# A change to a kernel

A Trainium2 kernel in raw Bass. Each change is traced through the code before it is run; then its result is given, and at the end why.

## The inputs

From the reference program:

~~~python
kernel_name = 'mk_conv_preact_d1_conv_nchw384_946706'
_drawn_inputs = setup_inputs
def setup_inputs(seed: int = 0):
    np.random.seed(seed)
    _w = jnp.asarray
    def _rec_inputs():
        import jax
        import jax.numpy as jnp
        _gk = jax.random.key(seed)
        x = -4.65e-05 + 0.9999 * jax.random.normal(jax.random.fold_in(_gk, 1), (32, 384, 64, 64), jnp.float32)
        return x
    x = _rec_inputs()
    def _L0_conv_setup():
        import jax, jax.numpy as jnp
        from jax import lax
        import numpy as np
        H, W = (64, 64)
        K = 5
        SIGMA = 0.5
        CHAN_PER_POS = 8
        INIT_STRIDE = 16
        BATCH = 32
        def _num_offsets(h, w, s):
            ny = (h - s) // s * 2 + 1
            nx = (w - s) // s * 2 + 1
            return (ny, nx, ny * nx - 1)
        def _displace(x, off_int):
            _, _, _, h, w = x.shape
            def shift_one(xp, dxy):
                dx, dy = (dxy[0], dxy[1])
                ys = jnp.arange(h) - dy
                xs = jnp.arange(w) - dx
                ym = (ys >= 0) & (ys < h)
                xm = (xs >= 0) & (xs < w)
                ysc = jnp.clip(ys, 0, h - 1)
                xsc = jnp.clip(xs, 0, w - 1)
                out = xp[:, :, ysc][:, :, :, xsc]
                return out * (ym[:, None] & xm[None, :]).astype(xp.dtype)
            return jax.vmap(shift_one, in_axes=(1, 0), out_axes=1)(x, off_int)
        key = jax.random.key(seed)
        k1, k2 = jax.random.split(key)
        ny, nx, npos = _num_offsets(H, W, INIT_STRIDE)
        C = npos * CHAN_PER_POS
        x = jax.random.normal(k1, (BATCH, C, H, W), dtype=jnp.float32)
        offs = []
        for ih in range(-(ny // 2), ny // 2 + 1):
            for iw in range(-(nx // 2), nx // 2 + 1):
                if ih == 0 and iw == 0:
                    continue
                offs.append([iw * INIT_STRIDE, ih * INIT_STRIDE])
        offset = jnp.asarray(np.array(offs, dtype=np.float32))
        offset = offset + jax.random.uniform(k2, offset.shape, dtype=jnp.float32, minval=-0.4, maxval=0.4)
        return {'x': x, 'offset': offset}
    _L0_conv_all = _L0_conv_setup()
    _L0_conv_in = {k: v for k, v in _L0_conv_all.items() if k in ('offset', )}
    del _L0_conv_all
    return {
        "x": x,
        "L0_conv_offset": _L0_conv_in["offset"],
    }
def setup_inputs(seed=0):
    import zlib
    import numpy as np
    out = dict(_drawn_inputs(seed))
    spreads = {}
    factors = {}
    for name, (base, spread) in spreads.items():
        noise = np.random.default_rng([zlib.crc32(name.encode()), seed]).standard_normal(out[name].shape)
        drawn = base * np.exp(spread * noise) if base else spread * noise
        out[name] = jnp.asarray(drawn.astype(out[name].dtype))
    for name, factor in factors.items():
        out[name] = (out[name] * factor).astype(out[name].dtype)
    return out
~~~

## The kernel

This version passes the check below.

~~~python
import concourse.bass as bass
from concourse import mybir
from contextlib import ExitStack
F32 = mybir.dt.float32
F16 = mybir.dt.float16
I32 = mybir.dt.int32
ALU = mybir.AluOpType
ACT = mybir.ActivationFunctionType
AX = mybir.AxisListType
BATCH, CH, HW = 32, 384, 64
P = 128
POSITIONS = 48
B = 2
LANES = 4
R = 4
BLOCKS = HW // R
SUPER = 24
NSUPER = CH // SUPER
Q = SUPER // LANES
POS = 3
QP = Q // POS
GROUPS = 2
QG = Q // GROUPS
ROW = R * HW
STEP = Q * ROW
HALF = QG * ROW
CHUNK = HALF // 2
STEPS = BATCH // B
TOTAL = NSUPER * STEPS
SLOTS = 16
QUAD = 4
AHEAD = 10
DRAIN = 3
KINDS = R + 1
TAPS = 5
EPS = 1e-5
ROUND = 12582912.0
FAR = 200.0
def displaced_conv(nc: bass.Bass, x: bass.AP, offset: bass.AP, out: bass.AP):
    def tiled(a):
        return a.rearrange("(m b) (s q a) (h r) w -> m b s (a h) q (r w)", b=B, s=NSUPER, q=Q, a=LANES, r=R)
    x_t, out_t = tiled(x), tiled(out)
    off_row = offset.rearrange("(o p) k -> o (p k)", o=1)
    with ExitStack() as ctx:
        def sb(name, shape, dt=F32):
            return ctx.enter_context(nc.sbuf_tensor(name, shape, dt))
        def sem(name):
            return ctx.enter_context(nc.semaphore(name))
        xin = sb("xin", [P, SLOTS, Q, ROW])
        norm = sb("norm", [P, 2, R, Q * HW])
        norm_hi = sb("norm_hi", [P, 2, R, Q * HW], F16)
        norm_lo = sb("norm_lo", [P, 2, R, Q * HW], F16)
        y = sb("y", [P, 2, POS, R, LANES, 32])
        stats = sb("stats", [P, 4, 2, 2 * GROUPS, 6])
        both = sb("both", [P, 2, QUAD * GROUPS, 3])
        mean_sq = sb("mean_sq", [P, 2, QUAD * GROUPS])
        minus_mean = sb("minus_mean", [P, 2, QUAD * GROUPS])
        inner = sb("inner", [P, 2, QUAD * GROUPS])
        spread = sb("spread", [P, 2, QUAD * GROUPS])
        var = sb("var", [P, 2, QUAD * GROUPS])
        rstd = sb("rstd", [P, 2, QUAD * GROUPS])
        bias = sb("bias", [P, 2, QUAD * GROUPS])
        mhalf = sb("mhalf", [P, QUAD * GROUPS])
        ones = sb("ones", [P, P])
        next_hi = sb("next_hi", [P, POS, R, P], F16)
        next_lo = sb("next_lo", [P, POS, R, P], F16)
        ay_hi = sb("ay_hi", [P, POS, R, P], F16)
        ay_lo = sb("ay_lo", [P, POS, R, P], F16)
        ax = sb("ax", [P, POS, HW])
        lane_i = sb("lane_i", [P, 1], I32)
        lane = sb("lane", [P, 1])
        half_lane = sb("half_lane", [P, 1])
        low_a = sb("low_a", [P, 1])
        low = sb("low", [P, 1])
        image = sb("image", [P, 1])
        same = sb("same", [P, B])
        back = sb("back", [P, 1])
        column_i = sb("column_i", [P, P // B, B], I32)
        column = sb("column", [P, P // B, B])
        grid_i = sb("grid_i", [P, KINDS, HW], I32)
        grid = sb("grid", [P, KINDS, HW])
        src_i = sb("src_i", [P, KINDS], I32)
        src = sb("src", [P, KINDS])
        off = sb("off", [P, POSITIONS, 2])
        offc = sb("offc", [P, POSITIONS, 2])
        rnd_a = sb("rnd_a", [P, POSITIONS, 2])
        rnd = sb("rnd", [P, POSITIONS, 2])
        sub = sb("sub", [P, POSITIONS, 2])
        tap = sb("tap", [P, TAPS, POSITIONS * 2])
        tap_sq = sb("tap_sq", [P, TAPS, POSITIONS * 2])
        tap_e = sb("tap_e", [P, TAPS, POSITIONS * 2])
        tap_sum = sb("tap_sum", [P, POSITIONS, 2])
        tap_inv = sb("tap_inv", [P, POSITIONS, 2])
        shift5 = sb("shift5", [P, POSITIONS, KINDS])
        sub5 = sb("sub5", [P, POSITIONS, KINDS])
        inv5 = sb("inv5", [P, POSITIONS, KINDS])
        place5 = sb("place5", [P, POSITIONS, KINDS])
        ok_lo = sb("ok_lo", [P, POSITIONS, KINDS])
        ok_hi = sb("ok_hi", [P, POSITIONS, KINDS])
        valid5 = sb("valid5", [P, POSITIONS, KINDS])
        gain5 = sb("gain5", [P, POSITIONS, KINDS])
        t_int = sb("t_int", [P, POS, KINDS, HW])
        t_full = sb("t_full", [P, POS, KINDS, HW])
        t_isq = sb("t_isq", [P, POS, KINDS, HW])
        t_fsq = sb("t_fsq", [P, POS, KINDS, HW])
        t_exp = sb("t_exp", [P, POS, KINDS, HW])
        t_msk = sb("t_msk", [P, POS, KINDS, HW])
        t_val = sb("t_val", [P, POS, KINDS, HW])
        t_hi = sb("t_hi", [P, POS, R, HW], F16)
        t_lo = sb("t_lo", [P, POS, R, HW], F16)
        yp = ctx.enter_context(nc.psum_tensor("yp", [P, LANES, 512], F32))
        xp = ctx.enter_context(nc.psum_tensor("xp", [P, 4, 2, R * HW], F32))
        loaded = [sem(f"loaded{i}") for i in range(SLOTS)]
        stored = [sem(f"stored{i}") for i in range(SLOTS)]
        off_loaded = sem("off_loaded")
        bn_done = sem("bn_done")
        stats_ready = sem("stats_ready")
        stat_summed = sem("stat_summed")
        sums_ready = sem("sums_ready")
        small = sem("small")
        coef_ready = sem("coef_ready")
        norm_ready = sem("norm_ready")
        hi0_ready = sem("hi0_ready")
        hi1_ready = sem("hi1_ready")
        lo_ready = sem("lo_ready")
        y_done = sem("y_done")
        y_ready = sem("y_ready")
        x_done = sem("x_done")
        result_ready = sem("result_ready")
        consts = sem("consts")
        filled = sem("filled")
        shifts = sem("shifts")
        prep = sem("prep")
        taps_sq = sem("taps_sq")
        taps_exp = sem("taps_exp")
        dist_ready = sem("dist_ready")
        sq_ready = sem("sq_ready")
        exp_ready = sem("exp_ready")
        made = sem("made")
        t_hi_ready = sem("t_hi_ready")
        t_lo_ready = sem("t_lo_ready")
        next_hi_ready = sem("next_hi_ready")
        next_lo_ready = sem("next_lo_ready")
        mats_ready = sem("mats_ready")
        ax_ready = sem("ax_ready")
        block = ctx.enter_context(nc.Block())
        SMALLS = 6
        MADES = 2
        MATS = 2
        IOTAS = 2 * LANES + 1 + LANES + 2 * 2
        FILLS = 2
        ADDS = 2
        def run(step):
            def superblock(c, head=False, tail=False):
                for s in range(STEPS):
                    step(c, s, head, tail)
            superblock(0, head=True)
            with nc_engine[0].Fori(1, NSUPER - 1) as c:
                superblock(c)
            superblock(NSUPER - 1, tail=True)
        nc_engine = [None]
        @block.sync
        def _(sync):
            sync.dma_start(off[:, :, :], off_row.to_broadcast([P, 2 * POSITIONS])).then_inc(off_loaded, 16)
            def load(c, s):
                for b in range(B):
                    sync.dma_start(xin[b:P:B, s], x_t[s, b, c]).then_inc(loaded[s], 16)
            def store(c, s):
                for b in range(B):
                    sync.dma_start(out_t[s, b, c], xin[b:P:B, s]).then_inc(stored[s], 16)
            def body(c, head=False, tail=False):
                for s in range(STEPS):
                    sync.wait_ge(result_ready, ADDS * (STEPS * c + s + 2))
                    store(c, s)
                    back_s = (s - DRAIN) % SLOTS
                    if s >= DRAIN and not tail:
                        sync.wait_ge(stored[back_s], 16 * B * (c + 1))
                        load(c + 1, back_s)
                    if s < DRAIN and not head:
                        sync.wait_ge(stored[back_s], 16 * B * c)
                        load(c, back_s)
            for s in range(SLOTS):
                load(0, s)
            body(0, head=True)
            with sync.Fori(1, NSUPER - 1) as c:
                body(c)
            body(NSUPER - 1, tail=True)
            for s in range(SLOTS):
                sync.wait_ge(stored[s], 16 * B * NSUPER)
        @block.gpsimd
        def _(pool):
            nc_engine[0] = pool
            for a in range(LANES):
                rows = slice(32 * a, 32 * a + 32)
                pool.iota(grid_i[rows, 0:R, :], pattern=[[1, R], [-1, R], [-R, BLOCKS]], base=0,
                          channel_multiplier=R // B).then_inc(consts, 1)
                pool.iota(src_i[rows, 0:R], pattern=[[1, R]], base=0, channel_multiplier=R // B).then_inc(consts, 1)
                pool.iota(lane_i[rows], pattern=[[0, 1]], base=0, channel_multiplier=1).then_inc(consts, 1)
            pool.wait_ge(consts, 3 * LANES)
            pool.iota(column_i[:], pattern=[[0, P // B], [1, B]], base=0, channel_multiplier=0).then_inc(consts, 1)
            pool.wait_ge(consts, 3 * LANES + 1)
            for q in range(QP):
                rows = slice(64 * q, 64 * q + 64)
                pool.iota(grid_i[rows, R:KINDS, :], pattern=[[0, 1], [-1, HW]], base=0,
                          channel_multiplier=1).then_inc(consts, 1)
                pool.iota(src_i[rows, R:KINDS], pattern=[[0, 1]], base=0, channel_multiplier=1).then_inc(consts, 1)
            pool.wait_ge(consts, IOTAS)
            pool.memset(mhalf[:, :], -0.5).then_inc(filled, 1)
            def distances(c):
                if c is 0:
                    pool.wait_ge(shifts, 1)
                else:
                    pool.wait_ge(mats_ready, MATS * c)
                at = bass.ds(POS * c, POS)
                pool.tensor_tensor(t_int[:], grid[:, None, :, :].to_broadcast([P, POS, KINDS, HW]),
                                   shift5[:, at, :].unsqueeze(3).to_broadcast([P, POS, KINDS, HW]),
                                   ALU.add).then_inc(dist_ready, 1)
                pool.wait_ge(dist_ready, 2 * c + 1)
                pool.tensor_tensor(t_full[:], t_int[:],
                                   sub5[:, at, :].unsqueeze(3).to_broadcast([P, POS, KINDS, HW]),
                                   ALU.add).then_inc(dist_ready, 1)
            def low_matrices(c):
                pool.wait_ge(t_hi_ready, c + 1)
                pool.tensor_tensor(t_lo[:], t_val[:, :, 0:R], t_hi[:], ALU.subtract).then_inc(t_lo_ready, 1)
            def square_means(pair, j):
                pool.wait_ge(bn_done, 2 * GROUPS * 2 * (pair + 1))
                means = stats[:, j].rearrange("p t g s -> p (t g) s")
                pool.tensor_tensor(means[:, :, 0:6:3], means[:, :, 1:6:3], means[:, :, 1:6:3],
                                   ALU.mult).then_inc(stats_ready, 1)
            def coefficients(quad, v):
                mean = both[:, v, :, 1]
                pool.wait_ge(sums_ready, 2 * (quad + 1))
                pool.tensor_tensor(mean_sq[:, v], mean, mean, ALU.mult).then_inc(small, 1)
                pool.tensor_scalar(minus_mean[:, v], mean, -1.0, 0.0, ALU.mult, ALU.add).then_inc(small, 1)
                pool.tensor_scalar(inner[:, v], both[:, v, :, 2], 2.0 / CHUNK, EPS, ALU.mult,
                                   ALU.add).then_inc(small, 1)
                pool.wait_ge(small, SMALLS * quad + 3)
                pool.tensor_tensor(spread[:, v], inner[:, v], both[:, v, :, 0], ALU.add).then_inc(small, 1)
                pool.wait_ge(small, SMALLS * quad + 4)
                pool.tensor_tensor(var[:, v], spread[:, v], mean_sq[:, v], ALU.subtract).then_inc(small, 1)
                pool.wait_ge(small, SMALLS * quad + 5)
                pool.tensor_tensor(rstd[:, v], var[:, v], mhalf[:, :], ALU.pow).then_inc(small, 1)
                pool.wait_ge(small, SMALLS * quad + 6)
                pool.tensor_tensor(bias[:, v], minus_mean[:, v], rstd[:, v], ALU.mult).then_inc(coef_ready, 1)
            def low_part(t, v, g, first=False):
                if g == 0:
                    pool.wait_ge(hi0_ready, t + 1)
                    if not first:
                        pool.wait_ge(y_done, t - 1)
                else:
                    pool.wait_ge(hi1_ready, t + 1)
                    pool.wait_ge(norm_ready, GROUPS * (t + 1))
                cols = slice(QG * HW * g, QG * HW * (g + 1))
                pool.tensor_tensor(norm_lo[:, v, :, cols], norm[:, v, :, cols], norm_hi[:, v, :, cols],
                                   ALU.subtract).then_inc(lo_ready, 1)
            distances(0)
            square_means(0, 0)
            square_means(1, 1)
            coefficients(0, 0)
            low_matrices(0)
            square_means(2, 2)
            square_means(3, 3)
            for g in range(GROUPS):
                low_part(0, 0, g, first=True)
            def step(c, s, head, tail):
                t, quad = STEPS * c + s, QUAD * c + s // QUAD
                more = not (tail and s == STEPS - 1)
                for g in range(GROUPS):
                    if more:
                        low_part(t + 1, (s + 1) % 2, g, first=head and s == 0)
                if s % QUAD == 1 and not (tail and s // QUAD + 1 >= STEPS // QUAD):
                    coefficients(quad + 1, (s // QUAD + 1) % 2)
                if s % 2 == 0 and not (tail and s // 2 + 4 >= STEPS // 2):
                    square_means(STEPS // 2 * c + s // 2 + 4, s // 2 % 4)
                if not tail:
                    if s == 3:
                        distances(c + 1)
                    if s == 8:
                        low_matrices(c + 1)
            run(step)
        @block.vector
        def _(dve):
            nc_engine[0] = dve
            n = [0]
            def own(ins):
                n[0] += 1
                ins.then_inc(prep, 1)
            def settle():
                dve.wait_ge(prep, n[0])
            def tsc(o, i, s1, s2, op0, op1):
                own(nc.vector.tensor_scalar(o, i, s1, s2, op0, op1))
            def shift_and_fraction():
                dve.wait_ge(consts, IOTAS)
                own(nc.vector.tensor_copy(lane[:], lane_i[:]))
                own(nc.vector.tensor_copy(column[:], column_i[:]))
                own(nc.vector.tensor_copy(grid[:], grid_i[:]))
                own(nc.vector.tensor_copy(src[:], src_i[:]))
                settle()
                tsc(half_lane[:], lane[:], 0.5, -0.25, ALU.mult, ALU.add)
                settle()
                tsc(low_a[:], half_lane[:], ROUND, 0.0, ALU.add, ALU.add)
                settle()
                tsc(low[:], low_a[:], -ROUND, 0.0, ALU.add, ALU.add)
                settle()
                own(nc.vector.scalar_tensor_tensor(out=image[:], in0=low[:], scalar=-2.0, in1=lane[:],
                                                   op0=ALU.mult, op1=ALU.add))
                settle()
                own(nc.vector.tensor_copy(same[:, 1:2], image[:]))
                tsc(same[:, 0:1], image[:], -1.0, 1.0, ALU.mult, ALU.add)
                tsc(back[:], image[:], -float(R // B), 0.0, ALU.mult, ALU.add)
                settle()
                nc.vector.tensor_scalar(ones[:].rearrange("p (n b) -> p n b", b=B), column[:], image[:, 0:1],
                                        1.0 / 256, ALU.is_equal, ALU.mult).then_inc(filled, 1)
                tsc(grid[:, 0:R], grid[:, 0:R], back[:, 0:1], 0.0, ALU.add, ALU.add)
                tsc(src[:, 0:R], src[:, 0:R], back[:, 0:1], 0.0, ALU.add, ALU.add)
                dve.wait_ge(off_loaded, 16)
                tsc(offc[:], off[:], FAR, -FAR, ALU.min, ALU.max)
                settle()
                tsc(rnd_a[:], offc[:], ROUND, 0.0, ALU.add, ALU.add)
                settle()
                tsc(rnd[:], rnd_a[:], -ROUND, 0.0, ALU.add, ALU.add)
                settle()
                own(nc.vector.tensor_tensor(sub[:], offc[:], rnd[:], ALU.subtract))
                for kind in range(KINDS):
                    own(nc.vector.tensor_copy(shift5[:, :, kind], rnd[:, :, 1 if kind < R else 0]))
                settle()
                for kind in range(KINDS):
                    own(nc.vector.tensor_copy(sub5[:, :, kind], sub[:, :, 1 if kind < R else 0]))
                for k in range(TAPS):
                    tsc(tap[:, k, :], sub[:].rearrange("p n k -> p (n k)"), float(k - TAPS // 2), 0.0, ALU.add, ALU.add)
                settle()
                nc.vector.engine_nop().then_inc(shifts, 1)
                nc.vector.engine_nop().then_inc(taps_sq, 1)
            def all_gains():
                own(nc.vector.tensor_tensor(place5[:], shift5[:],
                                            src[:, None, :].to_broadcast([P, POSITIONS, KINDS]), ALU.add))
                settle()
                tsc(ok_lo[:], place5[:], 0.0, 0.0, ALU.is_ge, ALU.add)
                tsc(ok_hi[:], place5[:], float(HW - 1), 0.0, ALU.is_le, ALU.add)
                dve.wait_ge(taps_exp, 1)
                own(nc.vector.tensor_reduce(tap_sum[:].rearrange("p n k -> p (n k)"),
                                            tap_e[:].rearrange("p t m -> p m t"), AX.X, ALU.add))
                settle()
                own(nc.vector.reciprocal(tap_inv[:], tap_sum[:]))
                own(nc.vector.tensor_tensor(valid5[:], ok_lo[:], ok_hi[:], ALU.mult))
                settle()
                for kind in range(KINDS):
                    own(nc.vector.tensor_copy(inv5[:, :, kind], tap_inv[:, :, 1 if kind < R else 0]))
                settle()
                own(nc.vector.tensor_tensor(gain5[:], valid5[:], inv5[:], ALU.mult))
                settle()
            def values(c):
                dve.wait_ge(exp_ready, c + 1)
                if c is not 0:
                    dve.wait_ge(ax_ready, c)
                nc.vector.scalar_tensor_tensor(out=t_msk[:].rearrange("p a k w -> p (a k w)"),
                                               in0=t_isq[:].rearrange("p a k w -> p (a k w)"), scalar=4.0,
                                               in1=t_exp[:].rearrange("p a k w -> p (a k w)"),
                                               op0=ALU.is_le, op1=ALU.mult).then_inc(made, 1)
                dve.wait_ge(made, MADES * c + 1)
                nc.vector.tensor_tensor(t_val[:], t_msk[:],
                                        gain5[:, bass.ds(POS * c, POS), :].unsqueeze(3).to_broadcast([P, POS, KINDS, HW]),
                                        ALU.mult).then_inc(made, 1)
            def fill_low(c):
                dve.wait_ge(t_lo_ready, c + 1)
                if c is not 0:
                    dve.wait_ge(mats_ready, MATS * c)
                for b in range(B):
                    nc.vector.tensor_scalar(next_lo[:].rearrange("p n r (m b) -> p (n r m) b", b=B)[:, :, b],
                                            t_lo[:].rearrange("p n r m -> p (n r m)"), same[:, b:b + 1], 0.0,
                                            ALU.mult, ALU.add).then_inc(next_lo_ready, 1)
            def swap_rows(c):
                if c is not 0:
                    dve.wait_ge(y_done, STEPS * c)
                dve.wait_ge(next_lo_ready, B * (c + 1))
                nc.vector.tensor_copy(ay_lo[:], next_lo[:]).then_inc(mats_ready, 1)
                dve.wait_ge(next_hi_ready, B * (c + 1))
                nc.vector.tensor_copy(ay_hi[:], next_hi[:]).then_inc(mats_ready, 1)
            def swap_columns(c):
                dve.wait_ge(made, MADES * (c + 1))
                if c is not 0:
                    dve.wait_ge(x_done, ADDS * STEPS * c)
                nc.vector.tensor_copy(ax[:], t_val[:, :, R, :]).then_inc(ax_ready, 1)
            def statistics(c, s, t, g, pair=None):
                if g == 0:
                    dve.wait_ge(loaded[s], 16 * B * (c + 1))
                if pair is not None:
                    dve.wait_ge(stat_summed, pair - 3)
                for h in range(2):
                    nc.vector.bn_stats(stats[:, s // 2 % 4, s % 2, 2 * g + h, :],
                                       xin[:, s, QG * g:QG * (g + 1)].rearrange("p q f -> p (q f)")
                                       [:, CHUNK * h:CHUNK * (h + 1)]).then_inc(bn_done, 1)
            def sums(pair, j):
                n = 2 * GROUPS
                dve.wait_ge(stat_summed, pair + 1)
                nc.vector.tensor_reduce(both[:, j // 2, n * (j % 2):n * (j % 2 + 1)],
                                        xp[:, 3, 1, 0:n * 12].rearrange("p (n e f) -> p n f e", e=4, f=3),
                                        AX.X, ALU.add).then_inc(sums_ready, 1)
            def high_part(t, v, quad, cv, i, first=False):
                dve.wait_ge(coef_ready, quad + 1)
                if not first:
                    dve.wait_ge(y_done, t - 1)
                    dve.wait_ge(lo_ready, GROUPS * (t - 1))
                col = GROUPS * i + 1
                cols = slice(QG * HW, 2 * QG * HW)
                nc.vector.tensor_scalar(norm_hi[:, v, :, cols].rearrange("p r (q w) -> p q r w", w=HW),
                                        xin[:, t_slot[0], QG:].rearrange("p q (r w) -> p q r w", w=HW),
                                        rstd[:, cv, col:col + 1], bias[:, cv, col:col + 1],
                                        ALU.mult, ALU.add).then_inc(hi1_ready, 1)
            t_slot = [0]
            def add_x(t, s, part):
                dve.wait_ge(x_done, ADDS * t + part + 1)
                if part == 0:
                    at = xin[:, s, 0:4, :].rearrange("p (k h) f -> p h k f", h=QP)
                    nc.vector.tensor_tensor(at, xp[:, 0:2], at, ALU.add).then_inc(result_ready, 1)
                else:
                    at = xin[:, s, 4:6, :]
                    nc.vector.tensor_tensor(at, xp[:, 2:4, 0], at, ALU.add).then_inc(result_ready, 1)
            shift_and_fraction()
            for s in range(QUAD):
                for g in range(GROUPS):
                    statistics(0, s, s, g)
            sums(0, 0)
            sums(1, 1)
            all_gains()
            values(0)
            swap_columns(0)
            fill_low(0)
            swap_rows(0)
            for s in range(QUAD, 2 * QUAD):
                for g in range(GROUPS):
                    statistics(0, s, s, g)
            t_slot[0] = 0
            high_part(0, 0, 0, 0, 0, first=True)
            for s in range(2 * QUAD, AHEAD):
                for g in range(GROUPS):
                    statistics(0, s, s, g, pair=4 if g == 0 and s == 2 * QUAD else None)
            sums(2, 2)
            sums(3, 3)
            nc.vector.engine_nop().then_inc(result_ready, ADDS)
            def step(c, s, head, tail):
                t, quad = STEPS * c + s, QUAD * c + s // QUAD
                start = head and s == 0
                far = (s + AHEAD) % STEPS
                c_far = c + (s + AHEAD) // STEPS
                more = not (tail and s + AHEAD >= STEPS)
                s_old = (s - 1) % SLOTS
                if not (tail and s == STEPS - 1):
                    nxt = (s + 1) % STEPS
                    t_slot[0] = nxt
                    high_part(t + 1, nxt % 2, QUAD * c + (s + 1) // QUAD, nxt // QUAD % 2, nxt % QUAD, start)
                if more:
                    statistics(c_far, far, t + AHEAD, 0, STEPS // 2 * c + (s + AHEAD) // 2 if far % 2 == 0 else None)
                if s == STEPS - 1 and not tail:
                    swap_rows(c + 1)
                if s % 2 == 1 and not (tail and s // 2 + 4 >= STEPS // 2):
                    sums(STEPS // 2 * c + s // 2 + 4, s // 2 % 4)
                if not start:
                    add_x(t - 1, s_old, 0)
                if more:
                    statistics(c_far, far, t + AHEAD, 1)
                if not start:
                    add_x(t - 1, s_old, 1)
                if s == 0 and not head:
                    swap_columns(c)
                if not tail:
                    if s == 6:
                        values(c + 1)
                    if s == 10:
                        fill_low(c + 1)
            run(step)
            for part in range(ADDS):
                add_x(TOTAL - 1, STEPS - 1, part)
        @block.scalar
        def _(act):
            nc_engine[0] = act
            act.wait_ge(taps_sq, 1)
            nc.scalar.activation(tap_sq[:], tap[:], ACT.Square).then_inc(taps_sq, 1)
            act.wait_ge(taps_sq, 2)
            nc.scalar.activation(tap_e[:], tap_sq[:], ACT.Exp, scale=-2.0).then_inc(taps_exp, 1)
            def squares(c):
                act.wait_ge(dist_ready, 2 * c + 2)
                nc.scalar.activation(t_isq[:], t_int[:], ACT.Square).then_inc(sq_ready, 1)
                nc.scalar.activation(t_fsq[:], t_full[:], ACT.Square).then_inc(sq_ready, 1)
                act.wait_ge(sq_ready, 2 * c + 2)
                nc.scalar.activation(t_exp[:], t_fsq[:], ACT.Exp, scale=-2.0).then_inc(exp_ready, 1)
            def high_matrices(c):
                act.wait_ge(made, MADES * (c + 1))
                nc.scalar.activation(t_hi[:], t_val[:, :, 0:R], ACT.Copy).then_inc(t_hi_ready, 1)
            def fill_high(c, part):
                if part == 0:
                    act.wait_ge(t_hi_ready, c + 1)
                    if c is not 0:
                        act.wait_ge(mats_ready, MATS * c)
                nc.scalar.activation(next_hi[:].rearrange("p n r (m b) -> p (n r m) b", b=B)[:, :, part],
                                     t_hi[:].rearrange("p n r m -> p (n r m)"), ACT.Identity,
                                     scale=same[:, part:part + 1]).then_inc(next_hi_ready, 1)
            def normalise(t, s, quad, g, first):
                if g == 0:
                    act.wait_ge(coef_ready, quad + 1)
                    if not first:
                        act.wait_ge(lo_ready, GROUPS * (t - 1))
                cv, col = s // QUAD % 2, GROUPS * (s % QUAD) + g
                cols = slice(QG * HW * g, QG * HW * (g + 1))
                nc.scalar.activation(norm[:, s % 2, :, cols].rearrange("p r (q w) -> p q r w", w=HW),
                                     xin[:, s, QG * g:QG * (g + 1)].rearrange("p q (r w) -> p q r w", w=HW),
                                     ACT.Identity, bias=bias[:, cv, col:col + 1],
                                     scale=rstd[:, cv, col:col + 1]).then_inc(norm_ready, 1)
            def high_part(t, s, first):
                act.wait_ge(norm_ready, GROUPS * t + 1)
                if not first:
                    act.wait_ge(y_done, t - 1)
                cols = slice(0, QG * HW)
                nc.scalar.activation(norm_hi[:, s % 2, :, cols], norm[:, s % 2, :, cols],
                                     ACT.Copy).then_inc(hi0_ready, 1)
            def copy_y(t, v, first):
                act.wait_ge(y_done, t + 1)
                if not first:
                    act.wait_ge(x_done, ADDS * (t - 1))
                nc.scalar.activation(y[:, v].rearrange("p k r a m -> p a (k r) m"),
                                     yp[:, :, 0:POS * P].rearrange("p a (n m) -> p a n m", m=32),
                                     ACT.Copy).then_inc(y_ready, 1)
            squares(0)
            high_matrices(0)
            act.wait_ge(filled, FILLS)
            for part in range(B):
                fill_high(0, part)
            normalise(0, 0, 0, 0, True)
            high_part(0, 0, True)
            normalise(0, 0, 0, 1, True)
            def step(c, s, head, tail):
                t = STEPS * c + s
                start = head and s == 0
                nxt = (s + 1) % STEPS
                q_next = QUAD * c + (s + 1) // QUAD
                if not (tail and s == STEPS - 1):
                    normalise(t + 1, nxt, q_next, 0, start)
                    high_part(t + 1, nxt, start)
                    normalise(t + 1, nxt, q_next, 1, start)
                copy_y(t, s % 2, head and s <= 1)
                if not tail:
                    if s == 4:
                        squares(c + 1)
                    if s == 7:
                        high_matrices(c + 1)
                    if 9 <= s < 9 + B:
                        fill_high(c + 1, s - 9)
            run(step)
        @block.tensor
        def _(pe):
            def sum_stats(pair, j, t=None):
                pe.wait_ge(stats_ready, pair + 1)
                if t is not None:
                    pe.wait_ge(result_ready, ADDS * (t + 1))
                if pair is not 0:
                    pe.wait_ge(sums_ready, pair)
                nc.tensor.matmul(xp[:, 3, 1, 0:2 * GROUPS * 12], ones[:, :],
                                 stats[:, bass.ds(j, 1)].rearrange("p v t g s -> p (v t g s)"),
                                 start=True, stop=True).then_inc(stat_summed, 1)
            def y_products(t, v, first=False):
                pe.wait_ge(lo_ready, GROUPS * (t + 1))
                if not first:
                    pe.wait_ge(y_ready, t)
                for k in range(POS):
                    pairs = [(w, m, r) for r in range(R)
                             for w, m in ((norm_hi, ay_hi), (norm_hi, ay_lo), (norm_lo, ay_hi))]
                    for n, (w, m, r) in enumerate(pairs):
                        for a in range(LANES):
                            rows = slice(32 * a, 32 * a + 32)
                            last = nc.tensor.matmul(yp[:, a, P * k:P * (k + 1)], w[rows, v, r, P * k:P * (k + 1)],
                                                    m[rows, k, r, :], start=(n == 0), stop=(n == len(pairs) - 1))
                last.then_inc(y_done, 1)
            def x_products(t, v, pair=None):
                pe.wait_ge(y_ready, t + 1)
                pe.wait_ge(result_ready, ADDS * t + 1)
                for k in range(POS):
                    if k == 2:
                        pe.wait_ge(result_ready, ADDS * (t + 1))
                        if pair is not None:
                            pe.wait_ge(sums_ready, pair + 1)
                    for r in range(R):
                        for h in range(2):
                            rows = slice(64 * h, 64 * h + 64)
                            last = nc.tensor.matmul(xp[:, 2 * (k // 2) + h, k % 2, HW * r:HW * (r + 1)],
                                                    y[rows, v, k, r].rearrange("p a m -> p (a m)"), ax[rows, k],
                                                    start=True, stop=True)
                    if k > 0:
                        last.then_inc(x_done, 1)
            def two_steps(c, i, j, first=False, more=True):
                t = STEPS * c + 2 * i
                pair = STEPS // 2 * c + i + 4 if more else None
                pe.wait_ge(mats_ready, MATS * (c + 1))
                y_products(t, 0, first)
                if not first:
                    x_products(t - 1, 1)
                y_products(t + 1, 1)
                if more:
                    sum_stats(pair, j, t)
                pe.wait_ge(ax_ready, c + 1)
                x_products(t, 0, pair)
            pe.wait_ge(filled, FILLS)
            sum_stats(0, 0)
            for j in range(1, 4):
                sum_stats(j, j)
            two_steps(0, 0, 0, first=True)
            with pe.Fori(1, 4) as j:
                two_steps(0, j, j)
            with pe.Fori(0, 4) as j:
                two_steps(0, j + 4, j)
            with pe.Fori(1, NSUPER - 1) as c:
                with pe.Fori(0, 2) as h:
                    with pe.Fori(0, 4) as j:
                        two_steps(c, 4 * h + j, j)
            with pe.Fori(0, 4) as j:
                two_steps(NSUPER - 1, j, j)
            with pe.Fori(0, 4) as j:
                two_steps(NSUPER - 1, j + 4, j, more=False)
            x_products(TOTAL - 1, 1)
_INS = ["x", "L0_conv_offset"]
def kernel(**inputs):
    import numpy as _np
    import concourse.bacc as _bacc
    from concourse import mybir as _mybir
    from concourse.bass_utils import run_bass_kernel_spmd as _run
    nc = _bacc.Bacc("TRN2", target_bir_lowering=False, num_devices=1)
    arrays, args = {}, []
    for name in _INS:
        a = _np.ascontiguousarray(inputs[name])
        arrays[f"in_{name}_dram"] = a
        args.append(nc.dram_tensor(f"in_{name}_dram", a.shape, _mybir.dt.from_np(a.dtype), kind="ExternalInput").ap())
    args.append(nc.dram_tensor("out_dram", (BATCH, CH, HW, HW), F32, kind="ExternalOutput").ap())
    displaced_conv(nc, *args)
    r = _run(nc, [arrays], core_ids=[0])
    return r.results[0]["out_dram"]
~~~

## The check

Each version is built for the chip and then run in the instruction-level simulator with its race detector on. The run must end, and the outputs must be finite and agree with the reference within bounds. A version can fail by a data race, a semaphore race, a deadlock, NaN or inf, wrong values, a read of memory that it has not written, or a refusal by the build. The simulator fills memory that was never written with NaN and refuses most reads of bytes that still belong to an earlier tile. The race detector takes semaphore waits and drains, with what follows from them, as order. Queue order serves between TensorE's matmuls and transposes, except in the row-tile case below; on another engine it does not order a compute instruction's write after an earlier compute instruction's read, whatever the distance. It also counts as data races, when nothing orders them, two engines on one PSUM bank and 32-partition quadrant, reads included; two matmuls from different row tiles of one tiling mode into one bank and quadrant; and two Pool instructions in which different Q7 cores both read or both write the same 16 partitions, the cores being counted from each operand's start partition. A wait on an engine's compute instruction covers its earlier compute instructions. Most reads of SBUF or PSUM bytes last written under another tensor's name are refused, padding included.

## Change 1, to the kernel above

~~~diff
--- before.py
+++ after.py
@@ -265,13 +265,13 @@
             def step(c, s, head, tail):
                 t, quad = STEPS * c + s, QUAD * c + s // QUAD
                 more = not (tail and s == STEPS - 1)
+                if s % 2 == 0 and not (tail and s // 2 + 4 >= STEPS // 2):
+                    square_means(STEPS // 2 * c + s // 2 + 4, s // 2 % 4)
                 for g in range(GROUPS):
                     if more:
                         low_part(t + 1, (s + 1) % 2, g, first=head and s == 0)
                 if s % QUAD == 1 and not (tail and s // QUAD + 1 >= STEPS // QUAD):
                     coefficients(quad + 1, (s // QUAD + 1) % 2)
-                if s % 2 == 0 and not (tail and s // 2 + 4 >= STEPS // 2):
-                    square_means(STEPS // 2 * c + s // 2 + 4, s // 2 % 4)
                 if not tail:
                     if s == 3:
                         distances(c + 1)
@@ -410,7 +410,7 @@
             t_slot = [0]
             def add_x(t, s, part):
                 dve.wait_ge(x_done, ADDS * t + part + 1)
-                if part == 0:
+                if part == 1:
                     at = xin[:, s, 0:4, :].rearrange("p (k h) f -> p h k f", h=QP)
                     nc.vector.tensor_tensor(at, xp[:, 0:2], at, ALU.add).then_inc(result_ready, 1)
                 else:
@@ -453,8 +453,6 @@
                     statistics(c_far, far, t + AHEAD, 0, STEPS // 2 * c + (s + AHEAD) // 2 if far % 2 == 0 else None)
                 if s == STEPS - 1 and not tail:
                     swap_rows(c + 1)
-                if s % 2 == 1 and not (tail and s // 2 + 4 >= STEPS // 2):
-                    sums(STEPS // 2 * c + s // 2 + 4, s // 2 % 4)
                 if not start:
                     add_x(t - 1, s_old, 0)
                 if more:
@@ -463,6 +461,8 @@
                     add_x(t - 1, s_old, 1)
                 if s == 0 and not head:
                     swap_columns(c)
+                if s % 2 == 0 and not (tail and s // 2 + 4 >= STEPS // 2):
+                    sums(STEPS // 2 * c + s // 2 + 4, s // 2 % 4)
                 if not tail:
                     if s == 6:
                         values(c + 1)
@@ -551,17 +551,24 @@
             def sum_stats(pair, j, t=None):
                 pe.wait_ge(stats_ready, pair + 1)
                 if t is not None:
-                    pe.wait_ge(result_ready, ADDS * (t + 1))
+                    pe.wait_ge(result_ready, ADDS * t + 1)
                 if pair is not 0:
                     pe.wait_ge(sums_ready, pair)
                 nc.tensor.matmul(xp[:, 3, 1, 0:2 * GROUPS * 12], ones[:, :],
                                  stats[:, bass.ds(j, 1)].rearrange("p v t g s -> p (v t g s)"),
                                  start=True, stop=True).then_inc(stat_summed, 1)
-            def y_products(t, v, first=False):
+            def y_products(t, v, first=False, pair=None, column_set=None):
                 pe.wait_ge(lo_ready, GROUPS * (t + 1))
                 if not first:
                     pe.wait_ge(y_ready, t)
                 for k in range(POS):
+                    if k == POS - 1:
+                        if not first:
+                            pe.wait_ge(result_ready, ADDS * t)
+                        if pair is not None:
+                            pe.wait_ge(sums_ready, pair + 1)
+                        if column_set is not None:
+                            pe.wait_ge(ax_ready, column_set)
                     pairs = [(w, m, r) for r in range(R)
                              for w, m in ((norm_hi, ay_hi), (norm_hi, ay_lo), (norm_lo, ay_hi))]
                     for n, (w, m, r) in enumerate(pairs):
@@ -570,19 +577,13 @@
                             last = nc.tensor.matmul(yp[:, a, P * k:P * (k + 1)], w[rows, v, r, P * k:P * (k + 1)],
                                                     m[rows, k, r, :], start=(n == 0), stop=(n == len(pairs) - 1))
                 last.then_inc(y_done, 1)
-            def x_products(t, v, pair=None):
-                pe.wait_ge(y_ready, t + 1)
-                pe.wait_ge(result_ready, ADDS * t + 1)
-                for k in range(POS):
-                    if k == 2:
-                        pe.wait_ge(result_ready, ADDS * (t + 1))
-                        if pair is not None:
-                            pe.wait_ge(sums_ready, pair + 1)
+            def x_products(v):
+                for k in (2, 0, 1):
                     for r in range(R):
-                        for h in range(2):
-                            rows = slice(64 * h, 64 * h + 64)
-                            last = nc.tensor.matmul(xp[:, 2 * (k // 2) + h, k % 2, HW * r:HW * (r + 1)],
-                                                    y[rows, v, k, r].rearrange("p a m -> p (a m)"), ax[rows, k],
+                        for h, m in ((0, 0), (1, 0), (0, 1), (1, 1)):
+                            rows, outs = slice(64 * h, 64 * h + 64), slice(64 * m, 64 * m + 64)
+                            last = nc.tensor.matmul(xp[outs, 2 * (k // 2) + h, k % 2, HW * r:HW * (r + 1)],
+                                                    y[rows, v, k, r].rearrange("p a m -> p (a m)")[:, outs], ax[rows, k],
                                                     start=True, stop=True)
                     if k > 0:
                         last.then_inc(x_done, 1)
@@ -592,12 +593,11 @@
                 pe.wait_ge(mats_ready, MATS * (c + 1))
                 y_products(t, 0, first)
                 if not first:
-                    x_products(t - 1, 1)
-                y_products(t + 1, 1)
+                    x_products(1)
                 if more:
-                    sum_stats(pair, j, t)
-                pe.wait_ge(ax_ready, c + 1)
-                x_products(t, 0, pair)
+                    sum_stats(pair, j, None if first else t)
+                y_products(t + 1, 1, False, pair, c + 1)
+                x_products(0)
             pe.wait_ge(filled, FILLS)
             sum_stats(0, 0)
             for j in range(1, 4):
@@ -615,7 +615,8 @@
                 two_steps(NSUPER - 1, j, j)
             with pe.Fori(0, 4) as j:
                 two_steps(NSUPER - 1, j + 4, j, more=False)
-            x_products(TOTAL - 1, 1)
+            pe.wait_ge(y_ready, TOTAL)
+            x_products(1)
 _INS = ["x", "L0_conv_offset"]
 def kernel(**inputs):
     import numpy as _np
~~~

### Trace

1. The diff, hunk by hunk.
   - Pool `step`: `square_means` moves ahead of the `low_part` calls (`stats`, `bn_done`, `stats_ready`).
   - `add_x`: part 0 now adds `xp[:, 2:4, 0]` (banks 2, 3), and part 1 adds `xp[:, 0:2]` (banks 0, 1).
   - Vector `step`: `sums` moves from odd s, before `add_x`, to even s, after both `add_x` parts and `swap_columns`.
   - `sum_stats`: its wait drops from `ADDS * (t + 1)` to `ADDS * t + 1`.
   - `y_products`: at k = 2 it gains waits on `result_ready`, `sums_ready` and `ax_ready`.
   - `x_products`: it loses all its waits, runs k as 2, 0, 1, and splits each product into two 64-partition outputs.
   - `two_steps`: `sum_stats` moves ahead of `y_products(t + 1)`, and the `ax_ready` wait goes inside that call.
   - Tail: `pe.wait_ge(y_ready, TOTAL)`, then `x_products(1)`.

2. Pool move. At step t (even), pair = t/2 + 4 covers steps t+8 and t+9. Vector runs the statistics of t+9 in its step t-1. Could the wait on `bn_done` now hold back `low_part(t + 1)` and close a cycle? Vector step t-1 needs `y_done` t-1 and x_products(t-2). The latter follows y(t-1), whose `lo_ready` comes from Pool step t-2. All of that is older, so there is no cycle. At t = 0, pair 4 needs `bn_done` 40, and the prologue runs ten steps of four. This closes.

3. Part swap against `x_done`. `if k > 0: last.then_inc(x_done, 1)` with order 2, 0, 1 increments after k = 2 and after k = 1. Part 0 waits for 2t+1, so k = 2 is done, and it reads banks 2 and 3. Part 1 waits for 2t+2, so k = 0 and 1 are done, and it reads banks 0 and 1. While part 0 reads, PE writes banks 0 and 1 only. This matches.

4. 64 by 64 tiles. `y[rows, v, k, r]` flattens to [64, 128], and `[:, outs]` leaves 64 columns. `ax[rows, k]` is [64, 64] and the output is 64 partitions by 64 columns, starting at 0 or 64. Can two row tiles meet in one bank? The bank is `2 * (k // 2) + h`, so row tile h = 0 uses banks 0 and 2, and h = 1 uses banks 1 and 3. They do not meet. Every product is `start=True, stop=True`, so cleared has_written bits harm nothing. The Trainium skill's page on TensorE places the tile by the operands' start partitions at 0/32/64/96, which these satisfy.

5. `result_ready` values. The nop gives 2; after add_x(t', part) the count is 2 + 2t' + part + 1. x(t-1) follows y(t), which waits for `ADDS * t` = 2t, and that means add_x(t-2) is complete. x(t) follows y(t+1), which waits for 2t+2, so add_x(t-1) is complete. In the first trip, y(1) waits for 2, met by the nop. The middle trip t = 256: y(256) waits for 512 = 2 + 2·254 + 2, so add_x(254) is done before x(255). In the loops, each x is covered by the y that stands in front of it.

6. `y_ready`. x(t-1) reads the copy made by copy_y(t-1), the t-th increment, and y(t) waited for `y_ready` t. The same holds for x(t) after y(t+1). Reuse of `y[:, v]` is held by `act.wait_ge(x_done, ADDS * (t - 1))`. This closes.

7. `sum_stats` in bank 3. It follows x(t-1) and waits for 2t+1, which is add_x(t-1, 0), the reader of banks 2 and 3. Part 1 may still read banks 0 and 1, which are other banks. Vector then reads `xp[:, 3, 1]` in `sums` of step t. Can x(t) with k = 2 write bank 3 during that read? y(t+1) waits for `sums_ready` pair+1 first, so it cannot. On the first trip t is None, but nothing has used bank 3 except earlier sums, ordered by `sums_ready` 4.

8. Deadlock around `sums`. PE y(t+1) at k = 2 waits for `sums` in Vector step t. Before it stand high_part(t+1) (y_done t), statistics, add_x(t-1) and, at s = 0, `swap_columns`, which needs `x_done` 32c. x(16c-1) and `sum_stats` are both issued before y(t+1), so all are reachable. `swap_rows` at step 16c+15 needs y(16c+15) done, whose own wait is for add_x(16c+13), a step earlier. No cycle.

9. Reuse of `both`. `sums(2q)` now runs in step 4q-8. Coefficients(q-2) read the same half. high_part(4q-7) in that very step waits for `coef_ready` q-1, which is the end of coefficients(q-2). Ordered.

10. `ax`. x(16c) is covered by `pe.wait_ge(ax_ready, column_set)` with c+1 inside y(16c+1). x(16c-1) still uses the old columns, and `swap_columns` waits for its `x_done`. Ordered.

11. The tail, with numbers. The last `two_steps` has t = 510: y(510), x(509), y(511), x(510). y(511) waits for `result_ready` 1022 = 2 + 2·509 + 2, so add_x(509) is done. Then come `pe.wait_ge(y_ready, TOTAL)` and x(511). By step 5, x(511) would need add_x(510), count 1024; that cover would sit in y(512), which does not exist. The removed `pe.wait_ge(result_ready, ADDS * t + 1)` and `ADDS * (t + 1)` had supplied it as 1023 and 1024.

12. Does `y_ready` 512 bring that order indirectly? copy_y(511) waits for `y_done` 512 and `x_done` 1020. `y_done` 512 comes from y(511), issued before x(510), and carries Vector only as far as add_x(509). `x_done` 1020 is x(509). In the final Scalar step `normalise` and `high_part` are skipped, so no other Vector progress enters. add_x(510, 0) itself waits for `x_done` 1021, posted by x(510) at k = 2. Nothing makes PE wait for it.

13. The accesses that meet: Vector's add_x(510, 0) reads `xp[:, 2:4, 0]` while x(511) writes the same bytes at k = 2. add_x(510, 1) reads `xp[:, 0:2]`, later written at k = 0 and 1. The Trainium skill's PSUM page says engines touching one bank and quadrant together raise a collision and are not arbitrated. The unordered pair exists on every schedule, whichever access lands first. PE can reach x(511) straight after x(510), since copy_y(511) may finish during x(510).

14. Weighing. The loop body, the part swap, the tiles and the moved sums all close. The one fault is the final `x_products(1)`, with no wait on the adds of step 510. It blocks no engine, and wrong values would only follow from the same overlap. The forecast is a data race on `xp` in PSUM at the very end of the run.

Verdict before the run: it fails with a data race (chance of passing: 4 in 100).

### Result

The version failed with a data race.

~~~text
PsumBankConflict: PSUM bank conflict (core 0): PE WRITE(xp) and the earlier DVE READ(xp) both use PSUM bank 6, partitions 0-31, and nothing orders them: the earlier instruction is DVE instruction #2077 and engine PE is only synchronized with DVE instructions through #2076.
Prior Instruction I-2356 : DVE TensorTensor wait:S[x_done]>=509 out=[dt.float32@xin_set+22528:[[24576, 128], [1, 512]]] in=[dt.float32@xp_set+1024:[[2048, 128], [512, 2], [1, 256]], dt.float32@xin_set+22528:[[24576, 128], [1, 512]]] op=AluOpType.add  update:S[result_ready]++1
Current Instruction I-5531 :  PE Matmult wait:S[y_ready]>=256 out=[dt.float32@xp_set+1024:[[2048, 64], [1, 64]]] in=[dt.float32@ax_set+128:[[192, 64], [1, 64]], dt.float32@y_set+2560:[[3072, 64], [1, 64]]] start_tensor_calc=True stop_tensor_calc=True tile_size=(64, 64) tile_position=(0, 0) 
~~~

## Trying a fix

Steps 11 to 13 found it; only their sizes are doubled, TOTAL being 256. DVE's `x_done` 509 is add_x(254, 0); PE's `y_ready` 256 heads x(255) at k = 2, bank 6. The last product needs `result_ready` 512, `ADDS * TOTAL`, which the tail lacks.

~~~diff
--- before.py
+++ after.py
@@ -617,4 +617,5 @@
                 two_steps(NSUPER - 1, j + 4, j, more=False)
             pe.wait_ge(y_ready, TOTAL)
+            pe.wait_ge(result_ready, ADDS * TOTAL)
             x_products(1)
 _INS = ["x", "L0_conv_offset"]
~~~

The nop gives 2 and the adds of steps 0 to 254 give 510, so a count of 512 places every read of step 254 before x(255). Those adds need only `x_done` 509 and 510, posted by x(254), already issued, so no cycle forms. Inside the loops, y(t) supplies the matching wait for each x(t-1). The remaining risk is a second fault in the tiling or the moved sums, hidden behind this one; recounting them shows none. Chance of passing: 90 in 100.

The patched version passed the check.

The run confirms that the tail wait ends the race and blocks nothing; the patched version was not run on a chip. It is a cure. It holds the k = 2 product back for part 1 too, giving up that overlap; 511 before k = 2 and 512 before k = 0 inside the last product would also serve. "Only their sizes are doubled" is loose: 512 for TOTAL is double, but step 510 stands for 254.

## Why change 1 failed

Two engines that touch one PSUM bank and quadrant need an order between them; the check's text and the Trainium skill's PSUM page give that rule. Before the change, each `x_products` call held its own `result_ready` waits, `ADDS * t + 1` at its start and `ADDS * (t + 1)` at k = 2, so the call after the loops was protected as well. On a chip an overlap raises a collision error, and an early write would destroy products not yet added.

The trace in hindsight. The forecast was right; steps 11 to 13 decided it, and their order of events holds. Their numbers are false, because NSUPER and STEPS are both 16 and TOTAL is 256.
- Step 11, "the last `two_steps` has t = 510": it is 254. "1022" is 510, "count 1024" is 512, "1023 and 1024" are 511 and 512, x(511) is x(255), and y(512) is y(256).
- Step 12, "`y_ready` 512": 256. "`x_done` 1020" is 508, from x(253), and "1021" is 509.
- Step 13, "add_x(510, 0)": it is add_x(254, 0). Every step index from 509 to 512 in steps 11 to 13 is too large by 256.
- Step 14, "the adds of step 510": step 254.
- Step 5, "middle trip t = 256": t ends at 255.
- Step 3, "PE writes banks 0 and 1 only": not at the end, where nothing keeps x(255) from writing banks 2 and 3 of `xp` during that read.

The patched version's pass supports the closings of the loop body, the tiles and the moved `sums`.

To carry over. When a consumer's wait is moved out of a helper into the next call of another helper, check the last use after the loops, where that next call does not exist, and compute the trip counts from the constants.
